# A change to a kernel

A Trainium2 kernel in raw Bass. Each change is traced through the code before it is run; then its result is given, and at the end why.

## The inputs

The reference program's inputs, by name, type and shape:

~~~text
x: float32 [3125, 128]
src: int32 [103125]
dst: int32 [103125]
edge_attr_4: float32 [103125, 4]
edge_weight: float32 [103125]
L0_gnn_W1: float32 [128, 128]
L0_gnn_as1: float32 [4, 32]
L0_gnn_ad1: float32 [4, 32]
L0_gnn_b1: float32 [128]
L0_gnn_W2: float32 [128, 128]
L0_gnn_as2: float32 [4, 32]
L0_gnn_ad2: float32 [4, 32]
L0_gnn_b2: float32 [128]
L0_gnn_W3: float32 [128, 512]
L0_gnn_as3: float32 [4, 128]
L0_gnn_ad3: float32 [4, 128]
L0_gnn_b3: float32 [128]
L1_gnn_w1: float32 [128, 512]
L1_gnn_b1: float32 [512]
L1_gnn_w2: float32 [512, 128]
L1_gnn_b2: float32 [128]
L1_gnn_gamma: float32 [128]
L1_gnn_beta: float32 [128]
L2_gnn_Wk: float32 [6, 128, 128]
L2_gnn_bk: float32 [6, 128]
L2_gnn_bias: float32 [128]
L3_gnn_W_edge: float32 [4, 128, 128]
L3_gnn_b_edge: float32 [4, 128]
L3_gnn_W_ih: float32 [384, 128]
L3_gnn_W_hh: float32 [384, 128]
L3_gnn_b_ih: float32 [384]
L3_gnn_b_hh: float32 [384]
~~~

## The kernel

This version passes the check below. Parts that the changes do not touch are left out, as marked.

~~~python
from contextlib import ExitStack
import concourse.bass as bass
from concourse import mybir
from concourse.alu_op_type import AluOpType as ALU
F32 = mybir.dt.float32
F16 = mybir.dt.float16
BF16 = mybir.dt.bfloat16
I32 = mybir.dt.int32
ACT = mybir.ActivationFunctionType
AX = mybir.AxisListType.X
N = 3125
NB = 25
NP = NB * 128
E = 103125
EC = 808
EP = EC * 128
SLACK = 384
D = 128
H = 4
NT = 7
BIG = -3.0e38
SC = 4096.0
GR = 2
GRG = 4
NW = 13
NXT = 49
GEN = [128, 128, 128, 128, 128, 128, 32]
LNEPS = 1e-5
def tile_w(j):
    return min(512, NP - 512 * j)
class Queues:
    def __init__(self, nc, ctx):
        self.nc, self.ctx = nc, ctx
        self.q = {e: [] for e in ("pe", "dve", "act", "pool", "sp")}
        self.n = {}
        self.sem = {}
        self.own = {}
        self.pre = ""
        self.flag = {}
        self.per = {}
        self.it = None
    def _sem(self, name):
        if name not in self.sem:
            self.sem[name] = self.ctx.enter_context(self.nc.semaphore(f"s_{name}"))
            self.n[name] = 0
            self.own[name] = self.pre
        return self.sem[name]
    def wait(self, e, *tokens):
        most = {}
        flat = list(tokens)
        while flat:
            t = flat.pop(0)
            if isinstance(t, list):
                flat = t + flat
            elif t is not None:
                most[t[0]] = max(t[1], most.get(t[0], 0))
        for name, v in most.items():
            self.q[e].append(lambda eng, name=name, v=v: eng.wait_ge(
                self.sem[name], self.it * self.per[name] + v if name in self.per else v))
    def op(self, e, fn, *tokens):
        self.wait(e, *tokens)
        name = self.pre + e
        s = self._sem(name)
        self.n[name] += 1
        self.q[e].append(lambda eng: fn(eng).then_inc(s, 1))
        return (name, self.n[name])
    def raw(self, e, fn, *tokens):
        self.wait(e, *tokens)
        self.q[e].append(fn)
    def dma(self, e, sem, out, in_, *tokens):
        sem = self.pre + sem
        s = self._sem(sem)
        self.wait(e, *tokens)
        self.n[sem] += 16
        get = lambda a: a() if callable(a) else a
        self.q[e].append(lambda eng: eng.dma_start(get(out), get(in_)).then_inc(s, 16))
        return (sem, self.n[sem])
    def now(self):
        return [(k, v) for k, v in self.n.items() if v and self.own[k] == self.pre]
    def barrier(self, engines=None):
        now = self.now()
        for e in engines or self.q:
            self.wait(e, now)
    def general(self, build, pre="g_", flag="edges"):
        now = self.now()
        outer, self.q = self.q, {e: [] for e in self.q}
        for e in self.q:
            self.wait(e, now)
        was, self.pre = self.pre, pre
        build()
        self.barrier()
        self.pre = was
        inner, self.q = self.q, outer
        def branch(e):
            def emit(eng):
                with eng.If(self.flag[flag, e] != 0):
                    for fn in inner[e]:
                        fn(eng)
            return emit
        for e in self.q:
            self.q[e].append(branch(e))
# ... lines 102 to 107 left out
        turn = {k: v for k, v in self.now()}
        self.pre = was
        inner, self.q = self.q, outer
        def run(e):
            def emit(eng):
                self.per = turn
                with eng.Fori(0, count) as it:
                    self.it = it
                    for fn in inner[e]:
                        fn(eng)
                self.per = {}
            return emit
        def after(name, v):
            return lambda eng: eng.wait_ge(self.sem[name], v)
# ... lines 122 to 128 left out
    def emit(self, e, eng):
        for fn in self.q[e]:
            fn(eng)
def gnn_kernel(nc, x, src, dst, bnd, attr, ew,
# ... lines 133 to 136 left out
    P = Queues(nc, ctx)
# ... lines 138 to 141 left out
    sp = lambda sem, o, i, *w: P.dma("sp", sem, o, i, *w)
    def sb(name, shape, dt=F32, c=ctx):
        return c.enter_context(nc.sbuf_tensor(name, shape, dt))
    def dram(name, shape, dt):
        return nc.dram_tensor(name, shape, dt).ap()
    AT = [dram(f"AT{j}", (128, 4 * NB, tile_w(j)), F16) for j in range(NT)]
    AC = dram("AC", (NB, 128, NP), F16)
    AT2 = [dram(f"ATL{j}", (128, 4 * NB, tile_w(j)), F16) for j in range(NT)]
    AC2 = dram("ACL", (NB, 128, NP), F16)
    KT_D = dram("KTAB", (EP + SLACK, 4), F32)
    WS_D = dram("WSUM", (NW * 256,), F32)
    PS = ctx.enter_context(nc.psum_tensor("PS", [128, 8, 512], F32))
    PST = PS[:, 4:8, :].bitcast(F16)
    ident = sb("ident", [128, 128])
    identh = sb("identh", [128, 128], F16)
    io_i = sb("io_i", [128, 400], I32)
    ioh = sb("ioh", [128, 400], F16)
    iof = sb("iof", [128, 128])
    thr_i = sb("thr_i", [128, NW], I32)
    thr = sb("thr", [128, NW])
    thr25 = sb("thr25", [128, NW])
    thr100 = sb("thr100", [128, NW])
    epst = sb("epst", [128, 1])
    xr = sb("xr", [128, NB, D])
    net = sb("net", [128, 2 * NB])
    wmin = sb("wmin", [128, 4])
    flag = sb("flag", [128, 5])
    flag_i = sb("flag_i", [128, 2], I32)
    range_i = sb("range_i", [128, 3], I32)
    c0 = pool(lambda g: g.memset(ident[:], 1.0))
    t_id = pool(lambda g: g.affine_select(out=ident[:], in_=ident[:], compare_op=ALU.is_equal, fill=0.0,
                                          base=0, pattern=[[-1, 128]], channel_multiplier=1), c0)
    t_io = pool(lambda g: g.iota(io_i[:], pattern=[[1, 400]], base=0, channel_multiplier=0))
    t_th = pool(lambda g: g.iota(thr_i[:], pattern=[[256, NW]], base=0, channel_multiplier=GR))
    t_ep = dve(lambda v: v.memset(epst[:], LNEPS))
    t_idh = dve(lambda v: v.tensor_copy(identh[:], ident[:]), t_id)
    t_ioh = dve(lambda v: v.tensor_copy(ioh[:], io_i[:]), t_io)
    t_iof = dve(lambda v: v.tensor_copy(iof[:], io_i[:, 0:128]), t_io)
    t_thr = dve(lambda v: v.tensor_copy(thr[:], thr_i[:]), t_th)
    t_25 = dve(lambda v: v.tensor_scalar(thr25[:], thr[:], 25.0, None, ALU.mult), t_thr)
    t_100 = dve(lambda v: v.tensor_scalar(thr100[:], thr[:], 100.0, None, ALU.mult), t_thr)
    t_xz = dve(lambda v: v.memset(xr[:, NB - 1, :], 0.0))
    pa = ExitStack()
    lo_f = sb("lo_f", [128, EC], F32, pa)
    hi_f = sb("hi_f", [128, EC], F32, pa)
    w3 = sb("w3", [128, EC, 3], BF16, pa)
    KW = sb("KW", [128, NW, 3, 128], F32, pa)
# ... lines 189 to 219 left out
    t_a = sp("att", att[:], attr.rearrange("(p i) t -> p i t", p=128))
# ... lines 221 to 230 left out
    dst_r = dst[0:EP].rearrange("(c e) -> c e", e=128)
    def gather(sem, o, tab, ix, *w):
        s = P._sem(sem)
        P.wait("pool", *w)
        P.n[sem] += 16
        P.q["pool"].append(lambda g: g.indirect_dma_start(
            out=o, out_offset=None, in_=tab,
            in_offset=bass.IndirectOffsetOnAxis(ap=ix, axis=0)).then_inc(s, 16))
        return (sem, P.n[sem])
# ... lines 240 to 281 left out
    t2 = []
# ... lines 283 to 289 left out
    t1 = dve(lambda v: v.tensor_scalar(nbt[:], win2[:, :, 0, 127], 100.0 * GR, None, ALU.is_lt), t2)
    t1 = dve(lambda v: v.tensor_reduce(flag[:, 1:2], nbt[:], AX, ALU.max), t1)
# ... lines 292 to 294 left out
    t = dve(lambda v: v.tensor_copy(flag_i[:], flag[:, 3:5]), t)
    def load_flag(name, tile, col, *w):
        def emit_on(e):
            def emit(eng):
                P.flag[name, e] = eng.value_load(tile[0:1, col:col + 1], min_val=0, max_val=1)
            return emit
        for e in P.q:
            P.raw(e, emit_on(e), *w)
# ... lines 303 to 323 left out
    P.barrier()
    pb.close()
    pc = ExitStack()
    ST = [sb(f"ST{i}", [128, 5 * NB, 256], F16, pc) for i in range(2)]
    OM = [sb(f"OM{i}", [128, GR, 5 * NB], F16, pc) for i in range(6)]
    OL = [sb(f"OL{i}", [128, 128], F16, pc) for i in range(6)]
    WS = [sb(f"WS{i}", [128, 128], BF16, pc) for i in range(16)]
    HT = [sb(f"HT{i}", [128, 8, NB], BF16, pc) for i in range(2)]
    WH = [sb(f"WH{i}", [128, 8, 3, NB], BF16, pc) for i in range(3)]
    NG = NP // GR
    NBT = EC // 8
    t_ws = {}
    t_we = {}
    def deg_hot(i):
        c8 = slice(8 * i, 8 * i + 8)
        t = dve(lambda v: v.tensor_tensor(HT[i % 2][:], iof[:, 0:NB].unsqueeze(1).broadcast_to([128, 8, NB]),
                                          hi_f[:, c8].unsqueeze(2).broadcast_to([128, 8, NB]), ALU.is_equal),
                t_ws.get((i - 2, "w")))
        for a in range(3):
            t_ws[i, "w"] = pool(lambda g, a=a: g.tensor_tensor(
                WH[i % 3][:, :, a, :], HT[i % 2][:], w3[:, c8, a].unsqueeze(2).broadcast_to([128, 8, NB]),
                ALU.mult), t, t_we.get(i - 3))
        for c in range(8):
            t_ws[i, c] = pool(lambda g, c=c: g.tensor_scalar(
                WS[8 * (i % 2) + c][:], iof[:], lo_f[:, 8 * i + c:8 * i + c + 1], None, ALU.is_equal),
                t_we.get(i - 2))
    def deg_sum(i):
        for c in range(8):
            t_we[i] = pe(lambda p, c=c: p.matmul(
                PS[:, 3, 0:3 * NB], WS[8 * (i % 2) + c][:], WH[i % 3][:, c].rearrange("p a h -> p (a h)"),
                start=(i == 0 and c == 0), stop=(i == NBT - 1 and c == 7)), t_ws[i, c], t_ws[i, "w"])
    t_pc = {}
    ev = {}
    st_dma = {}
    pair = lambda a, w: a[:, 0:GR * w].rearrange("p (d c) -> p d c", d=GR)
    for g in range(NG):
        k, gl = divmod(g, 128)
        s2 = k % 2
        b = (g // 2) % 3
        sl = g % 6
        if g % 15 == 0 and g // 15 <= NBT:
            if g // 15 < NBT:
                deg_hot(g // 15)
            if g:
                deg_sum(g // 15 - 1)
        dve(lambda v, sl=sl, k=k, gl=gl: v.tensor_scalar(
            OM[sl][:, :, 0:4 * NB], pair(ioh, 4 * NB), KW[:, k, 0, gl:gl + 1], None, ALU.is_equal),
            t_pc.get(g - 6))
        dve(lambda v, sl=sl, k=k, gl=gl: v.tensor_scalar(
            OM[sl][:, :, 4 * NB:5 * NB], pair(ioh, NB), KW[:, k, 1, gl:gl + 1], None, ALU.is_equal))
        t = dve(lambda v, sl=sl, k=k, gl=gl: v.tensor_scalar(
            OL[sl][:], ioh[:, 0:128], KW[:, k, 2, gl:gl + 1], None, ALU.is_equal))
        t_pc[g] = pe(lambda p, sl=sl, b=b, g=g: p.matmul(
            PS[:, b, 250 * (g % 2):250 * (g % 2) + 250], OL[sl][:], OM[sl].rearrange("p d c -> p (d c)"),
            start=True, stop=True), t, ev.get(g // 2 - 3) if g % 2 == 0 else None)
        if g % 2:
            col = GR * (gl - 1)
            ev[g // 2] = act(lambda s, s2=s2, b=b, col=col: s.copy(
                ST[s2][:, :, col:col + 2 * GR], PS[:, b, 0:500].rearrange("p (d c) -> p c d", d=2 * GR)),
                t_pc[g], st_dma.get(k - 2) if col == 0 else None)
        if gl == 127 or g == NG - 1:
            wd = GR * (gl + 1)
            n0 = 256 * k
            tA = sp(f"st{s2}", AT[n0 // 512][:, :, n0 % 512:n0 % 512 + wd], ST[s2][:, 0:4 * NB, 0:wd], ev[g // 2])
            for db in range(wd // 128):
                c = slice(128 * db, 128 * db + 128)
                td = pool(lambda q, s2=s2, r=4 * NB + 2 * k + db, c=c: q.tensor_tensor(
                    ST[s2][:, r, c], ST[s2][:, r, c], identh[:], ALU.add), ev[g // 2])
            tC = sp(f"sc{s2}", AC[:, :, n0:n0 + wd].rearrange("h l d -> l h d"), ST[s2][:, 4 * NB:5 * NB, 0:wd], td)
            st_dma[k] = [tA, tC]
    t = dve(lambda v: v.tensor_reduce(net[:, 0:NB], PS[:, 3, 0:3 * NB].rearrange("p (a h) -> p h a", a=3), AX,
                                      ALU.add), t_we[NBT - 1])
    P.barrier()
    pc.close()
    pa.close()
    def general_build():
        q = ExitStack()
# ... lines 401 to 405 left out
        KD = sb("KD", [128, NXT, 3], F32, q)
        OG = sb("OG", [128, NXT, 628], F16, q)
        tot = sb("tot", [128, 500], F32, q)
        part = sb("part", [128, 2, 500], F16, q)
# ... lines 410 to 415 left out
        t1 = pool(lambda g: g.iota(kxi[:, 1, :], pattern=[[0, NB]], base=0, channel_multiplier=1))
# ... lines 417 to 426 left out
        for j in range(NT):
# ... lines 428 to 459 left out
            def count(p, j=j, s_ohm=s_ohm, s_mm=s_mm):
                with p.Fori(0, GEN[j]) as g:
                    with p.Fori(0, nx // NXT) as b:
                        p.wait_ge(s_ohm, g * (nx // NXT) + b + 1)
                        for c in range(NXT):
                            mm = p.matmul(PS[:, 0, 0:500], OG[:, c, 500:628], OG[:, c, 0:500],
                                          start=(c == 0), stop=(c == NXT - 1))
                        mm.then_inc(s_mm, 1)
            def store(a, j=j, s_cut=s_cut, s_st=s_st):
                a.sem_inc(s_st, 1)
                with a.Fori(0, GEN[j]) as g:
                    a.wait_ge(s_cut, g + 1)
                    for i, (ta, tc) in enumerate(((AT[j], AC), (AT2[j], AC2))):
                        a.dma_start(ta[:, :, bass.ds(g * GRG, GRG)],
                                    part[:, i, 0:400].rearrange("p (c d) -> p c d", d=GRG)).then_inc(s_st, 16)
                        a.dma_start(tc[:, :, bass.ds(g * GRG + 512 * j, GRG)].rearrange("h l d -> l h d"),
                                    part[:, i, 400:500].rearrange("p (c d) -> p c d", d=GRG)).then_inc(s_st, 16)
                    a.wait_ge(s_st, g * 64 + 65)
            P.barrier()
# ... lines 479 to 486 left out
        t1 = dve(lambda v: v.tensor_scalar(dpi[:, 1, :], dpi[:, 0, :], 7, None, ALU.logical_shift_right), t)
        t1 = dve(lambda v: v.tensor_copy(dpl[:, 1, :], dpi[:, 1, :]), t1)
        t1 = dve(lambda v: v.tensor_scalar(dpi[:, 0, :], dpi[:, 0, :], 127, None, ALU.bitwise_and), t1)
        dve(lambda v: v.tensor_copy(dpl[:, 0, :], dpi[:, 0, :]), t1)
        dve(lambda v: v.memset(net[:, NB:2 * NB], 0.0))
        def into():
            for c in range(8):
                col = lambda a, c=c: a[:, bass.ds(P.it * 8 + c, 1)]
                dve(lambda v, c=c, col=col: v.tensor_tensor(
                    wsd[:, c, :], iof[:], col(dpl[:, 0, :]).broadcast_to([128, 128]), ALU.is_equal))
                t = dve(lambda v, c=c, col=col: v.tensor_tensor(
                    wsh[:, c, :], iof[:, 0:NB], col(dpl[:, 1, :]).broadcast_to([128, NB]), ALU.is_equal))
                t = dve(lambda v, c=c, col=col: v.tensor_tensor(
                    wsh[:, c, :], wsh[:, c, :], col(kall[:, 0:EC, 3]).broadcast_to([128, NB]), ALU.mult), t)
                tm = pe(lambda p, c=c: p.matmul(PS[:, 0, 0:NB], wsd[:, c, :], wsh[:, c, :],
                                                start=(c == 0), stop=(c == 7)), t)
            dve(lambda v: v.tensor_tensor(net[:, NB:2 * NB], net[:, NB:2 * NB], PS[:, 0, 0:NB], ALU.add), tm)
# ... lines 504 to 509 left out
    def to_cols(rows, dst_T, *w):
        last = {}
        for j in range(NT):
            for q in range(tile_w(j) // 128):
                t = pe(lambda p, j=j, q=q: p.transpose(PS[:, j % 4, 128 * q:128 * q + 128],
                                                       rows[:, 4 * j + q, :], ident[:]),
                       *w, last.get(j - 4))
            last[j] = act(lambda s, j=j: s.copy(dst_T[:, 512 * j:512 * j + tile_w(j)],
                                                PS[:, j % 4, 0:tile_w(j)]), t)
        return last[NT - 1]
    def layernorm(rows, t1, t2, *w):
        m, r = t2[:, 0, :], t2[:, 1, :]
        bc = lambda a: a.unsqueeze(2).broadcast_to([128, NB, D])
        t = dve(lambda v: v.tensor_reduce(m, rows[:], AX, ALU.add), *w)
        t = dve(lambda v: v.tensor_scalar(m, m, 1.0 / D, None, ALU.mult), t)
        t = dve(lambda v: v.tensor_tensor(rows[:], rows[:], bc(m), ALU.subtract), t)
        t = act(lambda s: s.square(t1[:], rows[:]), t)
        t = dve(lambda v: v.tensor_reduce(r, t1[:], AX, ALU.add), t)
        t = act(lambda s: s.activation(r, r, ACT.Sqrt, bias=epst[:], scale=1.0 / D), t)
        t = dve(lambda v: v.reciprocal(r, r), t)
        return dve(lambda v: v.tensor_tensor(rows[:], rows[:], bc(r), ALU.mult), t)
    to_cols(xr, hA)
    P.barrier()
    SMAX = 16384.0
    STEP = 2.0 ** 60
    def gat(l, hin, hout, W, a_s, a_d, bias):
        last = l == 3
        C = 128 if last else 32
        C1 = C + 1
        F = H * C
# ... lines 540 to 545 left out
        G = sb(f"G{l}", [128, 16], F32, g)
# ... lines 547 to 551 left out
        else:
            Y = sb(f"Y{l}", [128, NB, H, 4 * C1], F16, m)
# ... lines 554 to 561 left out
        ab = sb(f"ab{l}", [128, 2, F], F32, u)
# ... lines 563 to 603 left out
        t1 = dve(lambda v: v.tensor_reduce(red[:, 0:4], acol[:, :, 0:4].rearrange("p k h -> p h k"), AX, ALU.max),
                 t_ac)
# ... lines 606 to 682 left out
        if last:
            NM = 6
            Mb = [hout[:, 512 * i:512 * i + 512] for i in range(NM)]
            rc = sb("rc3", [128, 4], F32, m)
        else:
            NM = 8
# ... lines 689 to 806 left out
        def exact():
# ... lines 808 to 811 left out
            SG = sb(f"sg{l}", [128, NB, 128], F16, q)
            ct = sb(f"ct{l}", [128, NP], F32, q)
            T = hout
            U = sb(f"U{l}", [128, NP], F32, q)
            cur = sb(f"cu{l}", [128, 8], F32, q)
            sm = sb(f"sm{l}", [128, 4], F32, q)
            def zeros():
                zer = SG.rearrange("p a b -> p (a b)")
                t = dve(lambda v: v.memset(zer, 0.0))
                for k in range(NB):
                    sp("z", AC2[k], zer, t)
# ... lines 823 to 913 left out
    def split(rows, hi, lo, *w):
        t = act(lambda s: s.mul(hi[:], rows[:], SC), *w)
        return dve(lambda v: v.scalar_tensor_tensor(out=lo[:], in0=rows[:], scalar=SC, in1=hi[:],
                                                    op0=ALU.mult, op1=ALU.subtract), t)
    q = ExitStack()
    hh = [sb(f"hh{i}", [128, NB, D], F16, pd) for i in range(2)]
    hl = [sb(f"hl{i}", [128, NB, D], F16, pd) for i in range(2)]
# ... lines 921 to 937 left out
    first = t_xT
    for k in range(NB):
        tc = sp(f"cf{k % 4}", Cf[k % 4][:], AC[k], free.get(k - 4))
        for a, part in enumerate((hh[0], hl[0])):
# ... lines 942 to 947 left out
    def rest1():
        t = None
        for k in range(NB):
            tc = sp("cf", Cf[0][:], AC2[k], t)
            for part in (hh[0], hl[0]):
                for j in range(NT):
                    t = pe(lambda p, k=k, j=j, part=part: p.matmul(
                        PS[:, j, 0:tile_w(j)], part[:, k, :], Cf[0][:, 512 * j:512 * j + tile_w(j)],
                        start=False, stop=True, skip_group_check=True), tc)
# ... lines 957 to 959 left out
        wd = tile_w(j)
# ... lines 961 to 968 left out
        wd = tile_w(j)
        nb = wd // 128
# ... lines 971 to 977 left out
        for qq in range(nb):
# ... lines 979 to 1023 left out
    t1 = dve(lambda v: v.tensor_tensor(scl[:], net[:, 0:NB], net[:, NB:2 * NB], ALU.subtract))
# ... lines 1025 to 1028 left out
        nb = min(2, NB - 2 * j)
        for qq in range(nb):
# ... lines 1031 to 1034 left out
        psv = PS[:, 4 + j % 4, 0:256 * nb].rearrange("p (k a o) -> p k a o", a=2, o=128)
        ks = slice(2 * j, 2 * j + nb)
        t2 = dve(lambda v, psv=psv, ks=ks, nb=nb: v.tensor_tensor(
            t2x[:, ks, :], psv[:, :, 1, :], scl[:, ks].unsqueeze(2).broadcast_to([128, nb, 128]), ALU.mult),
            t, t_sc)
# ... lines 1040 to 1045 left out
    P.barrier()
    q.close()
    q = ExitStack()
    wer = sb("wer", [128, 4, 128], F32, q)
    weT = sb("weT", [128, 4, 128], F32, q)
    wir = sb("wir", [128, 2, 3, 128], F32, q)
    wgT = sb("wgT", [128, 2, 3, 128], F32, q)
    bet = sb("bet", [4, 128], F32, q)
    bi = sb("bi", [128, 2, 3], F32, q)
    brz = sb("brz", [128, 2], F32, q)
    sel = sb("sel", [128, 4, 4], F16, q)
    cnt = sb("cnt", [4, NP], F32, q)
    hN = [hT, hB]
    Ab = [sb(f"Ab{i}", [128, NB, 512], F16, q) for i in range(3)]
    ub = [sb(f"ub{i}", [128, 512], F32, q) for i in range(2)]
    mrf = mr.rearrange("p k d -> p (k d)")
    aT, rg, zg, hnb, ng, dd = (mrf[:, 512 * i:512 * i + 512] for i in range(6))
    sp("l3w", wer[:], We.rearrange("t o d -> o t d"))
    sp("l3w", wir[:, 0], Wih.rearrange("(g o) d -> o g d", o=128))
    sp("l3w", wir[:, 1], Whh.rearrange("(g o) d -> o g d", o=128))
    sp("l3w", bet[:], be)
    sp("l3w", bi[:, 0, :], bih)
    t_l3 = sp("l3w", bi[:, 1, :], bhh)
    for i in range(4):
        t = pe(lambda p, i=i: p.transpose(PS[:, 0, 128 * i:128 * i + 128], wer[:, i, :], ident[:]), t_l3)
    act(lambda s: s.copy(weT.rearrange("p t o -> p (t o)"), PS[:, 0, :]), t)
    for a in range(2):
        for i in range(3):
            t = pe(lambda p, a=a, i=i: p.transpose(PS[:, 1 + a, 128 * i:128 * i + 128], wir[:, a, i, :], ident[:]),
                   t_l3)
        t_wg = act(lambda s, a=a: s.copy(wgT[:, a].rearrange("p g o -> p (g o)"), PS[:, 1 + a, 0:384]), t)
    t_brz = dve(lambda v: v.tensor_tensor(brz[:], bi[:, 0, 0:2], bi[:, 1, 0:2], ALU.add), t_l3)
    t = dve(lambda v: v.memset(sel[:], 0.0))
    for i in range(4):
        t_sel = dve(lambda v, i=i: v.memset(sel[:, i, i:i + 1], 1.0), t)
    P.barrier()
    split(xr, hh[0], hl[0])
    to_cols(xr, hT)
    P.barrier()
    n = 0
    a_free = {}
    u_ev = {}
    nu = 0
    t_h = None
    for step in range(4):
        cur, nxt = hN[step % 2], hN[1 - step % 2]
        sh, sl = hh[step % 2], hl[step % 2]
        nh, nl = hh[1 - step % 2], hl[1 - step % 2]
        for j in range(NT):
            wd = tile_w(j)
            cs = slice(512 * j, 512 * j + wd)
            for ty in range(4):
                ab = Ab[n % 3]
                ta = sp(f"ab{n % 3}", ab[:, :, 0:wd], AT[j][:, NB * ty:NB * ty + NB, :], a_free.get(n - 3))
                ubank = nu % 2
                for k in range(NB):
                    for a, part in enumerate((sh, sl)):
                        t = pe(lambda p, ab=ab, k=k, part=part, wd=wd, ubank=ubank, a=a: p.matmul(
                            PS[:, ubank, 0:wd], part[:, k, :], ab[:, k, 0:wd],
                            start=(k == 0 and a == 0), stop=(k == NB - 1 and a == 1)),
                            ta if k == 0 and a == 0 else None, t_h if k == 0 and a == 0 else None,
                            u_ev.get(nu - 2) if k == 0 and a == 0 else None)
                tu = t
                if step == 0:
                    for k in range(NB):
                        t = pe(lambda p, ab=ab, k=k, ty=ty, wd=wd: p.matmul(
                            PS[0:4, 7, 0:wd], sel[:, ty, :], ab[:, k, 0:wd],
                            start=(k == 0 and ty == 0), stop=(k == NB - 1 and ty == 3)),
                            t_sel, u_ev.get("cnt"))
                a_free[n] = t
                def rest3(step=step, j=j, ty=ty, wd=wd, ubank=ubank, sh=sh, sl=sl, ab=Ab[(n + 1) % 3]):
                    ta = sp("ab", ab[:, :, 0:wd], AT2[j][:, NB * ty:NB * ty + NB, :])
                    for k in range(NB):
                        for part in (sh, sl):
                            pe(lambda p, k=k, part=part: p.matmul(
                                PS[:, ubank, 0:wd], part[:, k, :], ab[:, k, 0:wd],
                                start=False, stop=True, skip_group_check=True), ta)
                        if step == 0:
                            pe(lambda p, k=k: p.matmul(
                                PS[0:4, 7, 0:wd], sel[:, ty, :], ab[:, k, 0:wd],
                                start=False, stop=True, skip_group_check=True), ta)
                P.general(rest3)
                n += 1
                u_ev[nu] = act(lambda s, nu=nu, ubank=ubank, wd=wd: s.mul(
                    ub[nu % 2][:, 0:wd], PS[:, ubank, 0:wd], 1.0 / SC), tu, u_ev.get(("w", nu - 2)))
                if step == 0 and ty == 3:
                    u_ev["cnt"] = act(lambda s, cs=cs, wd=wd: s.copy(cnt[:, cs], PS[0:4, 7, 0:wd]), t)
                u_ev[("w", nu)] = pe(lambda p, nu=nu, ty=ty, wd=wd: p.matmul(
                    PS[:, 2, 0:wd], weT[:, ty, :], ub[nu % 2][:, 0:wd], start=(ty == 0), stop=False),
                    u_ev[nu], u_ev.get("a") if ty == 0 else None)
                nu += 1
            t = pe(lambda p, cs=cs, wd=wd: p.matmul(PS[:, 2, 0:wd], bet[:], cnt[:, cs], start=False, stop=True),
                   u_ev.get("cnt"))
            t_a = act(lambda s, wd=wd: s.copy(aT[:, 0:wd], PS[:, 2, 0:wd]), t, u_ev.get("gi"))
            u_ev["a"] = t_a
            gw = u_ev.get("g")
            for i in range(2):
                pe(lambda p, i=i, wd=wd: p.matmul(PS[:, 3 + i, 0:wd], wgT[:, 0, i, :], aT[:, 0:wd],
                                                  start=True, stop=False), t_a, gw)
                t = pe(lambda p, i=i, wd=wd, cur=cur, cs=cs: p.matmul(
                    PS[:, 3 + i, 0:wd], wgT[:, 1, i, :], cur[:, cs], start=False, stop=True))
                if i == 0:
                    t_r = t
                else:
                    t_z = t
            t_in = pe(lambda p, wd=wd: p.matmul(PS[:, 5, 0:wd], wgT[:, 0, 2, :], aT[:, 0:wd],
                                                start=True, stop=True))
            t_hn = pe(lambda p, wd=wd, cur=cur, cs=cs: p.matmul(PS[:, 6, 0:wd], wgT[:, 1, 2, :], cur[:, cs],
                                                                start=True, stop=True))
            u_ev["gi"] = t_hn
            t_r = act(lambda s, wd=wd: s.activation(rg[:, 0:wd], PS[:, 3, 0:wd], ACT.Sigmoid, bias=brz[:, 0:1]), t_r)
            t_z = act(lambda s, wd=wd: s.activation(zg[:, 0:wd], PS[:, 4, 0:wd], ACT.Sigmoid, bias=brz[:, 1:2]),
                      t_z, u_ev.get("h"))
            t = dve(lambda v, wd=wd: v.scalar_tensor_tensor(
                out=hnb[:, 0:wd], in0=PS[:, 6, 0:wd], scalar=bi[:, 1, 2:3], in1=rg[:, 0:wd],
                op0=ALU.add, op1=ALU.mult), t_hn, t_r)
            t = dve(lambda v, wd=wd: v.tensor_tensor(hnb[:, 0:wd], PS[:, 5, 0:wd], hnb[:, 0:wd], ALU.add), t)
            u_ev["g"] = [t, t_z]
            t_n = act(lambda s, wd=wd: s.activation(ng[:, 0:wd], hnb[:, 0:wd], ACT.Tanh, bias=bi[:, 0, 2:3]),
                      t, u_ev.get("h"))
            t = dve(lambda v, wd=wd, cur=cur, cs=cs: v.tensor_tensor(dd[:, 0:wd], cur[:, cs], ng[:, 0:wd],
                                                                     ALU.subtract), t_n)
            t = dve(lambda v, wd=wd: v.tensor_tensor(dd[:, 0:wd], dd[:, 0:wd], zg[:, 0:wd], ALU.mult), t, t_z)
            t = dve(lambda v, wd=wd, nxt=nxt, cs=cs: v.tensor_tensor(nxt[:, cs], dd[:, 0:wd], ng[:, 0:wd],
                                                                     ALU.add), t)
            u_ev["h"] = t
            nb = wd // 128
            for qq in range(nb):
                t1 = pe(lambda p, qq=qq, nxt=nxt, j=j: p.transpose(
                    PS[:, 7, 128 * qq:128 * qq + 128],
                    nxt[:, 512 * j + 128 * qq:512 * j + 128 * qq + 128], ident[:]), t, u_ev.get("tr"),
                    u_ev.get("cnt"))
            psv = PS[:, 7, 0:wd].rearrange("p (k c) -> p k c", c=128)
            if step < 3:
                t2 = act(lambda s, nh=nh, j=j, nb=nb, psv=psv: s.mul(nh[:, 4 * j:4 * j + nb, :], psv, SC), t1)
                t3 = dve(lambda v, nh=nh, nl=nl, j=j, nb=nb, psv=psv: v.scalar_tensor_tensor(
                    out=nl[:, 4 * j:4 * j + nb, :], in0=psv, scalar=SC, in1=nh[:, 4 * j:4 * j + nb, :],
                    op0=ALU.mult, op1=ALU.subtract), t2)
            else:
                t3 = dve(lambda v, j=j, nb=nb, psv=psv: v.tensor_tensor(
                    xr[:, 4 * j:4 * j + nb, :], xr[:, 4 * j:4 * j + nb, :], psv, ALU.add), t1)
            u_ev["tr"] = t3
            u_ev["cnt"] = t3 if step == 0 else u_ev.get("cnt")
        t_h = t3
    t = layernorm(xr, ln1, ln2, t3)
    sp("out", out[0:128 * (NB - 1), :].rearrange("(b p) d -> p b d", p=128), xr[:, 0:NB - 1, :], t)
    t = sp("out", out[128 * (NB - 1):N, :], xr[0:N - 128 * (NB - 1), NB - 1, :])
    P.wait("sp", t)
    q.close()
    pd.close()
    block = ctx.enter_context(nc.Block())
    @block.sync
    def _(eng):
        P.emit("sp", eng)
    @block.gpsimd
    def _(eng):
        P.emit("pool", eng)
    @block.scalar
    def _(eng):
        P.emit("act", eng)
    @block.vector
    def _(eng):
        P.emit("dve", eng)
    @block.tensor
    def _(eng):
        P.emit("pe", eng)
    ctx.close()
_INS = ["x", "src", "dst", "bnd", "edge_attr_4", "edge_weight",
# ... lines 1214 to 1221 left out
    def pad(v, fill):
        o = np.full((EP,) + v.shape[1:], fill, v.dtype)
        o[:E] = v
        return o
# ... lines 1226 to 1234 left out
def kernel(**inputs):
# ... lines 1236 to 1240 left out
    for name in _INS:
        arrays[f"in_{name}"] = a[name]
        args.append(nc.dram_tensor(f"in_{name}", a[name].shape, mybir.dt.from_np(a[name].dtype),
                                   kind="ExternalInput").ap())
    args.append(nc.dram_tensor("out_0", (N, D), F32, kind="ExternalOutput").ap())
# ... lines 1246 to 1249 left out
~~~

## The check

Each version is built for the chip and then run in the instruction-level simulator with its race detector on. The run must end, and the outputs must be finite and agree with the reference within bounds. A version can fail by a data race, a semaphore race, a deadlock, NaN or inf, wrong values, a read of memory that it has not written, or a refusal by the build. The simulator fills memory that was never written with NaN and refuses most reads of bytes that still belong to an earlier tile. The race detector takes semaphore waits and drains, with what follows from them, as order. Queue order serves between TensorE's matmuls and transposes, except in the row-tile case below; on another engine it does not order a compute instruction's write after an earlier compute instruction's read, whatever the distance. It also counts as data races, when nothing orders them, two engines on one PSUM bank and 32-partition quadrant, reads included; two matmuls from different row tiles of one tiling mode into one bank and quadrant; and two Pool instructions in which different Q7 cores both read or both write the same 16 partitions, the cores being counted from each operand's start partition. A wait on an engine's compute instruction covers its earlier compute instructions. Most reads of SBUF or PSUM bytes last written under another tensor's name are refused, padding included.

## Change 1, to the kernel above

~~~diff
--- before.py
+++ after.py
@@ -150,6 +150,7 @@
     AC2 = dram("ACL", (NB, 128, NP), F16)
     KT_D = dram("KTAB", (EP + SLACK, 4), F32)
     WS_D = dram("WSUM", (NW * 256,), F32)
+    CNT_D = dram("TCNT", (4, NP), F32)
     PS = ctx.enter_context(nc.psum_tensor("PS", [128, 8, 512], F32))
     PST = PS[:, 4:8, :].bitcast(F16)
     ident = sb("ident", [128, 128])
@@ -162,6 +163,7 @@
     thr25 = sb("thr25", [128, NW])
     thr100 = sb("thr100", [128, NW])
     epst = sb("epst", [128, 1])
+    sel = sb("sel", [128, 4, 4], F16)
     xr = sb("xr", [128, NB, D])
     net = sb("net", [128, 2 * NB])
     wmin = sb("wmin", [128, 4])
@@ -180,6 +182,9 @@
     t_thr = dve(lambda v: v.tensor_copy(thr[:], thr_i[:]), t_th)
     t_25 = dve(lambda v: v.tensor_scalar(thr25[:], thr[:], 25.0, None, ALU.mult), t_thr)
     t_100 = dve(lambda v: v.tensor_scalar(thr100[:], thr[:], 100.0, None, ALU.mult), t_thr)
+    t = dve(lambda v: v.memset(sel[:], 0.0))
+    for i in range(4):
+        dve(lambda v, i=i: v.memset(sel[:, i, i:i + 1], 1.0), t)
     t_xz = dve(lambda v: v.memset(xr[:, NB - 1, :], 0.0))
     pa = ExitStack()
     lo_f = sb("lo_f", [128, EC], F32, pa)
@@ -330,8 +335,18 @@
     WS = [sb(f"WS{i}", [128, 128], BF16, pc) for i in range(16)]
     HT = [sb(f"HT{i}", [128, 8, NB], BF16, pc) for i in range(2)]
     WH = [sb(f"WH{i}", [128, 8, 3, NB], BF16, pc) for i in range(3)]
+    CS = [sb(f"CS{i}", [4, 256], F32, pc) for i in range(2)]
     NG = NP // GR
     NBT = EC // 8
+    t_cs = {}
+    def type_sum(k, c, wd):
+        t = t_cs[k, "p"] = pe(lambda p: p.matmul(
+            PS[0:4, 4 + k % 2, 0:wd], sel[:, c // NB, :], ST[k % 2][:, c, 0:wd],
+            start=(c == 0), stop=(c == 4 * NB - 1)), ev_k[k] if c == 0 else None, t_cs.get(k - 2) if c == 0 else None)
+        if c == 4 * NB - 1:
+            t = act(lambda s: s.copy(CS[k % 2][:, 0:wd], PS[0:4, 4 + k % 2, 0:wd]), t, t_cs.get((k - 2, "d")))
+            t_cs[k] = t
+            t_cs[k, "d"] = sp("cs", CNT_D[:, 256 * k:256 * k + wd], CS[k % 2][:, 0:wd], t)
     t_ws = {}
     t_we = {}
     def deg_hot(i):
@@ -354,6 +369,7 @@
                 start=(i == 0 and c == 0), stop=(i == NBT - 1 and c == 7)), t_ws[i, c], t_ws[i, "w"])
     t_pc = {}
     ev = {}
+    ev_k = {}
     st_dma = {}
     pair = lambda a, w: a[:, 0:GR * w].rearrange("p (d c) -> p d c", d=GR)
     for g in range(NG):
@@ -376,14 +392,18 @@
         t_pc[g] = pe(lambda p, sl=sl, b=b, g=g: p.matmul(
             PS[:, b, 250 * (g % 2):250 * (g % 2) + 250], OL[sl][:], OM[sl].rearrange("p d c -> p (d c)"),
             start=True, stop=True), t, ev.get(g // 2 - 3) if g % 2 == 0 else None)
+        if k and gl < (50 if k == NW - 1 else 100):
+            for c in [gl] if k < NW - 1 else [2 * gl, 2 * gl + 1]:
+                type_sum(k - 1, c, 256)
         if g % 2:
             col = GR * (gl - 1)
             ev[g // 2] = act(lambda s, s2=s2, b=b, col=col: s.copy(
                 ST[s2][:, :, col:col + 2 * GR], PS[:, b, 0:500].rearrange("p (d c) -> p c d", d=2 * GR)),
-                t_pc[g], st_dma.get(k - 2) if col == 0 else None)
+                t_pc[g], [st_dma.get(k - 2), t_cs.get(k - 2)] if col == 0 else None)
         if gl == 127 or g == NG - 1:
             wd = GR * (gl + 1)
             n0 = 256 * k
+            ev_k[k] = ev[g // 2]
             tA = sp(f"st{s2}", AT[n0 // 512][:, :, n0 % 512:n0 % 512 + wd], ST[s2][:, 0:4 * NB, 0:wd], ev[g // 2])
             for db in range(wd // 128):
                 c = slice(128 * db, 128 * db + 128)
@@ -391,6 +411,8 @@
                     ST[s2][:, r, c], ST[s2][:, r, c], identh[:], ALU.add), ev[g // 2])
             tC = sp(f"sc{s2}", AC[:, :, n0:n0 + wd].rearrange("h l d -> l h d"), ST[s2][:, 4 * NB:5 * NB, 0:wd], td)
             st_dma[k] = [tA, tC]
+    for c in range(4 * NB):
+        type_sum(NW - 1, c, GR * 64)
     t = dve(lambda v: v.tensor_reduce(net[:, 0:NB], PS[:, 3, 0:3 * NB].rearrange("p (a h) -> p h a", a=3), AX,
                                       ALU.add), t_we[NBT - 1])
     P.barrier()
@@ -1053,7 +1075,6 @@
     bet = sb("bet", [4, 128], F32, q)
     bi = sb("bi", [128, 2, 3], F32, q)
     brz = sb("brz", [128, 2], F32, q)
-    sel = sb("sel", [128, 4, 4], F16, q)
     cnt = sb("cnt", [4, NP], F32, q)
     hN = [hT, hB]
     Ab = [sb(f"Ab{i}", [128, NB, 512], F16, q) for i in range(3)]
@@ -1075,118 +1096,152 @@
                    t_l3)
         t_wg = act(lambda s, a=a: s.copy(wgT[:, a].rearrange("p g o -> p (g o)"), PS[:, 1 + a, 0:384]), t)
     t_brz = dve(lambda v: v.tensor_tensor(brz[:], bi[:, 0, 0:2], bi[:, 1, 0:2], ALU.add), t_l3)
-    t = dve(lambda v: v.memset(sel[:], 0.0))
-    for i in range(4):
-        t_sel = dve(lambda v, i=i: v.memset(sel[:, i, i:i + 1], 1.0), t)
     P.barrier()
     split(xr, hh[0], hl[0])
     to_cols(xr, hT)
     P.barrier()
-    n = 0
-    a_free = {}
-    u_ev = {}
-    nu = 0
-    t_h = None
-    for step in range(4):
-        cur, nxt = hN[step % 2], hN[1 - step % 2]
-        sh, sl = hh[step % 2], hl[step % 2]
-        nh, nl = hh[1 - step % 2], hl[1 - step % 2]
+    t_cnt = sp("l3c", cnt[:], CNT_D)
+    def count_types():
+        e = None
         for j in range(NT):
             wd = tile_w(j)
-            cs = slice(512 * j, 512 * j + wd)
-            for ty in range(4):
-                ab = Ab[n % 3]
-                ta = sp(f"ab{n % 3}", ab[:, :, 0:wd], AT[j][:, NB * ty:NB * ty + NB, :], a_free.get(n - 3))
-                ubank = nu % 2
-                for k in range(NB):
-                    for a, part in enumerate((sh, sl)):
-                        t = pe(lambda p, ab=ab, k=k, part=part, wd=wd, ubank=ubank, a=a: p.matmul(
-                            PS[:, ubank, 0:wd], part[:, k, :], ab[:, k, 0:wd],
-                            start=(k == 0 and a == 0), stop=(k == NB - 1 and a == 1)),
-                            ta if k == 0 and a == 0 else None, t_h if k == 0 and a == 0 else None,
-                            u_ev.get(nu - 2) if k == 0 and a == 0 else None)
-                tu = t
-                if step == 0:
+            first = True
+            for tab in (AT, AT2):
+                for ty in range(4):
+                    ta = sp("ab", Ab[0][:, :, 0:wd], tab[j][:, NB * ty:NB * ty + NB, :], e)
                     for k in range(NB):
-                        t = pe(lambda p, ab=ab, k=k, ty=ty, wd=wd: p.matmul(
-                            PS[0:4, 7, 0:wd], sel[:, ty, :], ab[:, k, 0:wd],
-                            start=(k == 0 and ty == 0), stop=(k == NB - 1 and ty == 3)),
-                            t_sel, u_ev.get("cnt"))
-                a_free[n] = t
-                def rest3(step=step, j=j, ty=ty, wd=wd, ubank=ubank, sh=sh, sl=sl, ab=Ab[(n + 1) % 3]):
-                    ta = sp("ab", ab[:, :, 0:wd], AT2[j][:, NB * ty:NB * ty + NB, :])
-                    for k in range(NB):
-                        for part in (sh, sl):
-                            pe(lambda p, k=k, part=part: p.matmul(
-                                PS[:, ubank, 0:wd], part[:, k, :], ab[:, k, 0:wd],
-                                start=False, stop=True, skip_group_check=True), ta)
-                        if step == 0:
-                            pe(lambda p, k=k: p.matmul(
-                                PS[0:4, 7, 0:wd], sel[:, ty, :], ab[:, k, 0:wd],
-                                start=False, stop=True, skip_group_check=True), ta)
-                P.general(rest3)
-                n += 1
-                u_ev[nu] = act(lambda s, nu=nu, ubank=ubank, wd=wd: s.mul(
-                    ub[nu % 2][:, 0:wd], PS[:, ubank, 0:wd], 1.0 / SC), tu, u_ev.get(("w", nu - 2)))
-                if step == 0 and ty == 3:
-                    u_ev["cnt"] = act(lambda s, cs=cs, wd=wd: s.copy(cnt[:, cs], PS[0:4, 7, 0:wd]), t)
-                u_ev[("w", nu)] = pe(lambda p, nu=nu, ty=ty, wd=wd: p.matmul(
-                    PS[:, 2, 0:wd], weT[:, ty, :], ub[nu % 2][:, 0:wd], start=(ty == 0), stop=False),
-                    u_ev[nu], u_ev.get("a") if ty == 0 else None)
-                nu += 1
-            t = pe(lambda p, cs=cs, wd=wd: p.matmul(PS[:, 2, 0:wd], bet[:], cnt[:, cs], start=False, stop=True),
-                   u_ev.get("cnt"))
-            t_a = act(lambda s, wd=wd: s.copy(aT[:, 0:wd], PS[:, 2, 0:wd]), t, u_ev.get("gi"))
-            u_ev["a"] = t_a
-            gw = u_ev.get("g")
-            for i in range(2):
-                pe(lambda p, i=i, wd=wd: p.matmul(PS[:, 3 + i, 0:wd], wgT[:, 0, i, :], aT[:, 0:wd],
-                                                  start=True, stop=False), t_a, gw)
-                t = pe(lambda p, i=i, wd=wd, cur=cur, cs=cs: p.matmul(
-                    PS[:, 3 + i, 0:wd], wgT[:, 1, i, :], cur[:, cs], start=False, stop=True))
-                if i == 0:
-                    t_r = t
-                else:
-                    t_z = t
-            t_in = pe(lambda p, wd=wd: p.matmul(PS[:, 5, 0:wd], wgT[:, 0, 2, :], aT[:, 0:wd],
-                                                start=True, stop=True))
-            t_hn = pe(lambda p, wd=wd, cur=cur, cs=cs: p.matmul(PS[:, 6, 0:wd], wgT[:, 1, 2, :], cur[:, cs],
-                                                                start=True, stop=True))
-            u_ev["gi"] = t_hn
-            t_r = act(lambda s, wd=wd: s.activation(rg[:, 0:wd], PS[:, 3, 0:wd], ACT.Sigmoid, bias=brz[:, 0:1]), t_r)
-            t_z = act(lambda s, wd=wd: s.activation(zg[:, 0:wd], PS[:, 4, 0:wd], ACT.Sigmoid, bias=brz[:, 1:2]),
-                      t_z, u_ev.get("h"))
-            t = dve(lambda v, wd=wd: v.scalar_tensor_tensor(
-                out=hnb[:, 0:wd], in0=PS[:, 6, 0:wd], scalar=bi[:, 1, 2:3], in1=rg[:, 0:wd],
-                op0=ALU.add, op1=ALU.mult), t_hn, t_r)
-            t = dve(lambda v, wd=wd: v.tensor_tensor(hnb[:, 0:wd], PS[:, 5, 0:wd], hnb[:, 0:wd], ALU.add), t)
-            u_ev["g"] = [t, t_z]
-            t_n = act(lambda s, wd=wd: s.activation(ng[:, 0:wd], hnb[:, 0:wd], ACT.Tanh, bias=bi[:, 0, 2:3]),
-                      t, u_ev.get("h"))
-            t = dve(lambda v, wd=wd, cur=cur, cs=cs: v.tensor_tensor(dd[:, 0:wd], cur[:, cs], ng[:, 0:wd],
-                                                                     ALU.subtract), t_n)
-            t = dve(lambda v, wd=wd: v.tensor_tensor(dd[:, 0:wd], dd[:, 0:wd], zg[:, 0:wd], ALU.mult), t, t_z)
-            t = dve(lambda v, wd=wd, nxt=nxt, cs=cs: v.tensor_tensor(nxt[:, cs], dd[:, 0:wd], ng[:, 0:wd],
-                                                                     ALU.add), t)
-            u_ev["h"] = t
-            nb = wd // 128
-            for qq in range(nb):
-                t1 = pe(lambda p, qq=qq, nxt=nxt, j=j: p.transpose(
-                    PS[:, 7, 128 * qq:128 * qq + 128],
-                    nxt[:, 512 * j + 128 * qq:512 * j + 128 * qq + 128], ident[:]), t, u_ev.get("tr"),
-                    u_ev.get("cnt"))
-            psv = PS[:, 7, 0:wd].rearrange("p (k c) -> p k c", c=128)
-            if step < 3:
-                t2 = act(lambda s, nh=nh, j=j, nb=nb, psv=psv: s.mul(nh[:, 4 * j:4 * j + nb, :], psv, SC), t1)
-                t3 = dve(lambda v, nh=nh, nl=nl, j=j, nb=nb, psv=psv: v.scalar_tensor_tensor(
-                    out=nl[:, 4 * j:4 * j + nb, :], in0=psv, scalar=SC, in1=nh[:, 4 * j:4 * j + nb, :],
-                    op0=ALU.mult, op1=ALU.subtract), t2)
+                        e = pe(lambda p, k=k, ty=ty, wd=wd, first=first: p.matmul(
+                            PS[0:4, 7, 0:wd], sel[:, ty, :], Ab[0][:, k, 0:wd], start=first, stop=True,
+                            skip_group_check=True), ta, e if first else None)
+                        first = False
+            e = act(lambda s, j=j, wd=wd: s.copy(cnt[:, 512 * j:512 * j + wd], PS[0:4, 7, 0:wd]), e)
+    P.general(count_types)
+    a_free, u_ev, w_ev, t_ab = {}, {}, {}, {}
+    t_blk = {}
+    gru = {}
+    def accum(step, j, ty, ks):
+        n = 4 * (NT * step + j) + ty
+        wd = tile_w(j)
+        ab = Ab[n % 3]
+        if n not in t_ab:
+            t_ab[n] = sp(f"ab{n % 3}", ab[:, :, 0:wd], AT[j][:, NB * ty:NB * ty + NB, :], a_free.get(n - 3))
+        for k in ks:
+            for a, part in enumerate((hh[step % 2], hl[step % 2])):
+                a_free[n] = pe(lambda p, k=k, part=part, a=a: p.matmul(
+                    PS[:, n % 2, 0:wd], part[:, k, :], ab[:, k, 0:wd],
+                    start=(k == 0 and a == 0), stop=(k == NB - 1 and a == 1), skip_group_check=True),
+                    t_ab[n] if k == ks[0] else None, u_ev.get(n - 2) if k == 0 else None,
+                    t_blk.get((step, k // 4)) if a == 0 and (k % 4 == 0 or k == ks[0]) else None)
+    def close(step, j, ty):
+        n = 4 * (NT * step + j) + ty
+        wd = tile_w(j)
+        def rest3():
+            ab = Ab[(n + 2) % 3]
+            ta = sp("ab", ab[:, :, 0:wd], AT2[j][:, NB * ty:NB * ty + NB, :])
+            for k in range(NB):
+                for part in (hh[step % 2], hl[step % 2]):
+                    pe(lambda p, k=k, part=part: p.matmul(
+                        PS[:, n % 2, 0:wd], part[:, k, :], ab[:, k, 0:wd],
+                        start=False, stop=True, skip_group_check=True), ta)
+        P.general(rest3)
+        u_ev[n] = act(lambda s: s.mul(ub[n % 2][:, 0:wd], PS[:, n % 2, 0:wd], 1.0 / SC),
+                      a_free[n], w_ev.get(n - 2))
+    def weigh(step, j, ty):
+        n = 4 * (NT * step + j) + ty
+        wd = tile_w(j)
+        w_ev[n] = pe(lambda p: p.matmul(PS[:, 2, 0:wd], weT[:, ty, :], ub[n % 2][:, 0:wd],
+                                        start=(ty == 0), stop=False),
+                     u_ev[n], gru.get("a") if ty == 0 else None)
+    def gates_in(step, j):
+        wd = tile_w(j)
+        cs = slice(512 * j, 512 * j + wd)
+        t = pe(lambda p: p.matmul(PS[:, 2, 0:wd], bet[:], cnt[:, cs], start=False, stop=True), t_cnt)
+        gru["a"] = act(lambda s: s.copy(aT[:, 0:wd], PS[:, 2, 0:wd]), t, gru.get("gi"))
+    def gates(step, j):
+        wd = tile_w(j)
+        cs = slice(512 * j, 512 * j + wd)
+        cur, nxt = hN[step % 2], hN[1 - step % 2]
+        t_rz = []
+        for i in range(2):
+            pe(lambda p, i=i: p.matmul(PS[:, 3 + i, 0:wd], wgT[:, 1, i, :], cur[:, cs], start=True, stop=False),
+               gru.get("g"))
+            t_rz.append(pe(lambda p, i=i: p.matmul(PS[:, 3 + i, 0:wd], wgT[:, 0, i, :], aT[:, 0:wd],
+                                                   start=False, stop=True), gru["a"]))
+        t_hn = pe(lambda p: p.matmul(PS[:, 6, 0:wd], wgT[:, 1, 2, :], cur[:, cs], start=True, stop=True))
+        t_in = pe(lambda p: p.matmul(PS[:, 5, 0:wd], wgT[:, 0, 2, :], aT[:, 0:wd], start=True, stop=True))
+        gru["gi"] = t_in
+        t_r = act(lambda s: s.activation(rg[:, 0:wd], PS[:, 3, 0:wd], ACT.Sigmoid, bias=brz[:, 0:1]), t_rz[0])
+        t_z = act(lambda s: s.activation(zg[:, 0:wd], PS[:, 4, 0:wd], ACT.Sigmoid, bias=brz[:, 1:2]),
+                  t_rz[1], gru.get("h"))
+        t = dve(lambda v: v.scalar_tensor_tensor(out=hnb[:, 0:wd], in0=PS[:, 6, 0:wd], scalar=bi[:, 1, 2:3],
+                                                 in1=rg[:, 0:wd], op0=ALU.add, op1=ALU.mult), t_hn, t_r)
+        t = dve(lambda v: v.tensor_tensor(hnb[:, 0:wd], PS[:, 5, 0:wd], hnb[:, 0:wd], ALU.add), t, t_in)
+        gru["g"] = [t, t_z]
+        t_n = act(lambda s: s.activation(ng[:, 0:wd], hnb[:, 0:wd], ACT.Tanh, bias=bi[:, 0, 2:3]), t, gru.get("h"))
+        t = dve(lambda v: v.tensor_tensor(dd[:, 0:wd], cur[:, cs], ng[:, 0:wd], ALU.subtract), t_n)
+        t = dve(lambda v: v.tensor_tensor(dd[:, 0:wd], dd[:, 0:wd], zg[:, 0:wd], ALU.mult), t, t_z)
+        gru["h"] = dve(lambda v: v.tensor_tensor(nxt[:, cs], dd[:, 0:wd], ng[:, 0:wd], ALU.add), t)
+    def turn(step, j):
+        nxt = hN[1 - step % 2]
+        nh, nl = hh[1 - step % 2], hl[1 - step % 2]
+        wd = tile_w(j)
+        nb = wd // 128
+        for d in range(nb):
+            t1 = pe(lambda p, d=d: p.transpose(PS[:, 7, 128 * d:128 * d + 128],
+                                               nxt[:, 512 * j + 128 * d:512 * j + 128 * d + 128], ident[:]),
+                    gru["h"], gru.get("tr"))
+        psv = PS[:, 7, 0:wd].rearrange("p (k c) -> p k c", c=128)
+        ks = slice(4 * j, 4 * j + nb)
+        if step < 3:
+            t2 = act(lambda s: s.mul(nh[:, ks, :], psv, SC), t1)
+            t3 = dve(lambda v: v.scalar_tensor_tensor(out=nl[:, ks, :], in0=psv, scalar=SC, in1=nh[:, ks, :],
+                                                      op0=ALU.mult, op1=ALU.subtract), t2)
+        else:
+            t3 = dve(lambda v: v.tensor_tensor(xr[:, ks, :], xr[:, ks, :], psv, ALU.add), t1)
+        gru["tr"] = t_blk[step + 1, j] = t3
+    every = list(range(NB))
+    before = None
+    for step in range(4):
+        for j in range(NT):
+            if before and j == 0:
+                accum(step, 0, 0, every[0:6])
+                weigh(*before, 3)
+                gates_in(*before)
+                accum(step, 0, 0, every[6:12])
+                gates(*before)
+                accum(step, 0, 0, every[12:24])
+                turn(*before)
+                accum(step, 0, 1, every[0:24])
+                accum(step, 0, 0, every[24:])
+                close(step, 0, 0)
+                accum(step, 0, 1, every[24:])
+                close(step, 0, 1)
+                weigh(step, 0, 0)
             else:
-                t3 = dve(lambda v, j=j, nb=nb, psv=psv: v.tensor_tensor(
-                    xr[:, 4 * j:4 * j + nb, :], xr[:, 4 * j:4 * j + nb, :], psv, ALU.add), t1)
-            u_ev["tr"] = t3
-            u_ev["cnt"] = t3 if step == 0 else u_ev.get("cnt")
-        t_h = t3
+                accum(step, j, 0, every)
+                close(step, j, 0)
+                if before:
+                    weigh(*before, 3)
+                    gates_in(*before)
+                accum(step, j, 1, every)
+                close(step, j, 1)
+                weigh(step, j, 0)
+                if before:
+                    gates(*before)
+            accum(step, j, 2, every)
+            close(step, j, 2)
+            weigh(step, j, 1)
+            if before and j:
+                turn(*before)
+            accum(step, j, 3, every)
+            close(step, j, 3)
+            weigh(step, j, 2)
+            before = (step, j)
+    weigh(*before, 3)
+    gates_in(*before)
+    gates(*before)
+    turn(*before)
+    t3 = gru["tr"]
     t = layernorm(xr, ln1, ln2, t3)
     sp("out", out[0:128 * (NB - 1), :].rearrange("(b p) d -> p b d", p=128), xr[:, 0:NB - 1, :], t)
     t = sp("out", out[128 * (NB - 1):N, :], xr[0:N - 128 * (NB - 1), NB - 1, :])
~~~

### Trace

1. Hunks, in order.
 - `CNT_D`: new DRAM [4, 3200] F32.
 - `sel`: moved from the late stack `q` to `ctx`, with its memsets now at the start.
 - `CS`: two [4, 256] F32 buffers; `type_sum` uses PSUM banks 4 and 5, `ST`, semaphore `cs`, and PE, ACT and SP.
 - Block loop: PE gets `type_sum(k - 1, ...)`; the ACT copy into `ST` gets the extra token `t_cs.get(k - 2)`; a tail does block 12.
 - Late stage: `cnt` is loaded from `CNT_D` (`l3c`); `count_types` recomputes it under the general flag.
 - Step loop: rewritten as `accum`, `close`, `weigh`, `gates_in`, `gates`, `turn`. It uses banks 0/1 for accumulation, 2 for messages, 3 to 6 for gates and 7 for transposes.

2. `sel`. Who writes it before the first read? The full memset gives token `t`, the four 1.0 memsets wait on it, and `P.barrier()` before `pc` makes PE wait for DVE. The stationary slice is [128, 4] F16 and the moving slice [128, 256] F16, so the output is [4, 256] in one bank, which is legal. Growth is 32 bytes for `sel` and 2 KiB for `CS`; the stack total cannot be formed from the printed lines.

3. Trip counts. NG = 1600 and 1600 / 128 = 12.5, so k runs 0..12. For k = 1..11, gl < 100 gives c = 0..99 of block k-1. At k = 12, gl runs 0..63 and gl < 50 gives pairs 0..99 of block 11. The tail sums block 12 at width 128 = `GR * 64`. Every c // 25 is a type 0..3, and columns 256k match `n0`. The counts are right.

4. `ST` sharing. Could PE read a row while Pool adds `identh`? Pool writes r = 100 + 2k + db, and PE reads c < 100: disjoint. PE's first read waits `ev_k[k]`, the last ACT copy of the block, which covers the earlier ones. Overwriting for block k waits `t_cs.get(k - 2)`, the ACT evacuation that follows all PE reads of block k-2; it was queued at gl = 99 of block k-1 (gl = 49 twice for the last trip). It is thus already ahead on the ACT queue, so there is no cycle.

5. Banks 4 and 5. Other matmuls of this stage use banks 0..2 and 3. PE's c = 0 into bank 4 + k % 2 waits `t_cs.get(k - 2)`, the ACT read of the same bank. PE on block k and ACT on block k-1 are on different banks. No collision.

6. `CS` and semaphore `cs`. The lines are `t = act(... copy(CS[k % 2] ...), t, t_cs.get((k - 2, "d")))` and `t_cs[k, "d"] = sp("cs", CNT_D[...], CS[k % 2]..., t)`. There are two slots but one semaphore name, so tokens run ("cs", 16), ("cs", 32), ("cs", 48), ...
 - k = 0: ACT copies with no `cs` wait; SP issues D0, token 16.
 - k = 1: `(-1, "d")` is None, so again no `cs` wait; SP issues D1, token 32, after the copy alone.
 - k = 2: ACT waits cs >= 16, meant for D0.
 Is D1 ordered after D0's completion? D1's only token is copy 1 on ACT. Copy 1 waits PE, and PE's c = 0 waited `ev_k[1]` and None. The `ST` guards wait `st0`/`st1` and `sc0`/`sc1`, never `cs`. Nothing waits for D0 before D1 is issued, so both can be in flight together, and no token orders D1's increments after D0's.

7. Does queue order close it? Both come from SP. The Trainium skill's page "DMA: Bandwidth & Descriptors" says completion is not FIFO per issuing engine, and warns that two DMAs in flight on one semaphore let a later one's early increments satisfy a wait meant for the earlier; it asks for one semaphore per in-flight slot. So increments of D1 can meet the wait for D0. A middle trip, k = 7: the wait is cs >= 96 for D5 (token 96), D6 (token 112) is unobserved, and copy 6 waited only D4. The same holds at k = 12. About a block of work separates the two DMAs in time, but the detector does not take that distance as order. This is a wait that different increments can meet, and no printed line closes it.

8. The same wait guards the memory: copy 2 overwrites `CS[0]`, which D0 reads. At the last trip, if part of D11's increments filled the count, copy 12's write to `CS[0]` is unordered with D10's read. This is a consequence of the same ambiguity; the semaphore fault comes with the wait itself.

9. `CNT_D` reading. The stage-end `P.barrier()` waits the total of `cs`, where all thirteen must have landed, so `l3c` reads completed bytes. `gates_in` waits `t_cnt`. Under the flag, `count_types` first waits everything, each DMA waits the last PE or ACT reader, and the inner barrier covers `cnt`.

10. `accum` buffers. `n` starts at 0; slot n % 3 waits `a_free[n - 3]`, final by then. At a step change, say n = 28: `accum` on 28 and 29 hold slots 1 and 2 and banks 0 and 1. Their k = 0 waits are `u_ev[26]` and `u_ev[27]`, both closed. `close` 28 uses `Ab[(n + 2) % 3]` = slot 0, whose last readers were tile 27. Loading of `ab` has one semaphore per slot, each reuse ordered through PE.

11. Early start of the next step. k = 0..23 need blocks 0..5 of the new `hh`; `turn(step, 5)` was called in tile 6, so `t_blk` holds them. k = 24 runs only after `turn(*before)` set block 6, and waits it. Correct.

12. `ub` and bank 2. `close` 28 waits `w_ev[26]`, `close` 29 waits `w_ev[27]` from `weigh(*before, 3)`. `weigh(step, 0, 0)` restarts bank 2 after waiting `gru["a"]`. ACT's `aT` overwrite waits `gru["gi"]`, now `t_in`, the last reader on PE.

13. `gates`. Banks 3 to 6 wait `gru["g"]`, covering DVE and ACT readers. `t_r` reaches the previous `rg` reader through PE; `zg` and `ng` wait `gru["h"]`; bank 5 is read after `t_in`. `cur` was seen by PE in an earlier `turn`. In `turn`, bank 7 waits `gru["tr"]`, and `nh` is written after PE's older reads. All closed.

14. Weighing. Values, banks and the rewritten loop hold. The standing fault is `cs`: one semaphore for two rotating slots, waited at intermediate values from k = 2 on with the next DMA unordered against the one awaited. It arises early in the run and on the fast path. Forecast: a semaphore race at ACT's wait for `cs`. The remaining doubt is whether the detector treats same-queue DMA increments as ordered.

Verdict before the run: it fails with a semaphore race (chance of passing: 17 in 100).

### Result

The version failed with a semaphore race.

~~~text
SemaphoreRace: Activation (I-19030) waits for semaphore $117 s_cs >= 16, which can be met by SP (I-109) (incremented it to 16) and also by SP (I-115) (incremented it to 32): on hardware the wait may pass after either.
~~~

## Trying a fix

Steps 6 and 7 already found this fault. `Activation (I-19030)` is the copy of k = 2 waiting for `s_cs >= 16`; `SP (I-109)` is D0, reaching 16, and `SP (I-115)` is D1, reaching 32 with no order after D0. Each `CS` slot needs its own semaphore.

~~~diff
--- before.py
+++ after.py
@@ -347,5 +347,5 @@
             t = act(lambda s: s.copy(CS[k % 2][:, 0:wd], PS[0:4, 4 + k % 2, 0:wd]), t, t_cs.get((k - 2, "d")))
             t_cs[k] = t
-            t_cs[k, "d"] = sp("cs", CNT_D[:, 256 * k:256 * k + wd], CS[k % 2][:, 0:wd], t)
+            t_cs[k, "d"] = sp(f"cs{k % 2}", CNT_D[:, 256 * k:256 * k + wd], CS[k % 2][:, 0:wd], t)
     t_ws = {}
     t_we = {}
~~~

D2 raises `cs0` only after copy 2, and copy 2 waits for `cs0` at 16, so D2 cannot meet that wait; every later pair in a slot repeats this order, and `cs1` does the same for odd blocks. The stage-end barrier covers both totals, seven DMAs on `cs0` and six on `cs1`. The cost is one more semaphore and no memory. A second fault in the rewritten step loop, hidden so far, is the main remaining risk. Chance of passing: 87 in 100.

The patched version passed the check.

The run confirms the cure for the paths that the check took; the patched version was not run on a chip. Each `CS` slot now has its own semaphore, so the next store on it follows a copy that waited for the previous one. Both stores may still be in flight together, and nothing of the change is given up; the cost is one more semaphore. The printed lines show no other place to mend.

## Why change 1 failed

The deciding rule is in the message and in the Trainium skill's page "DMA: Bandwidth & Descriptors": completion is not FIFO per issuing engine, so a wait for the first of two DMAs in flight on one semaphore can be met by increments of the other. Before the change there was no `CS` and no `cs`: ACT copied the counts straight into `cnt`, ordered by engine tokens, and the existing drains of `ST` already used `st{s2}` and `sc{s2}`.

A chip is exposed too. By that page a four-partition HWDGE store uses at most four engines, and at least 12 of its 16 increments come at once; with the stores of blocks 10 and 11 in flight, `cs` can reach the awaited count before block 10's has read `CS[0]`, which copy 12 then overwrites. This was not run on a chip; the gap of about a block should make it rare.

The trace in hindsight. Step 6 decided it, by listing which tokens each copy and store really waits for; step 7 rejected SP queue order. Step 4 has a small false remark: "gl = 49 twice for the last trip". At k = 12, gl = 49 issues c = 98 and c = 99, and only c = 99 queues the copy, so once; that copy belongs to block 11 and guards no reuse of `ST`. The result settles the closing doubt: the detector does not take the completion increments of these two DMAs as ordered by the queue that issued them. Step 8's overwrite of `CS[0]` by copy 12 is the same fault's consequence and is gone in the patched version. That version's pass also bears out steps 9 to 13 for the paths that the check ran; nothing printed shows whether it took the flagged branches, `count_types` and `rest3`.

To carry over. When an added double buffer is drained by DMAs, check whether both slots share one semaphore that is waited at intermediate values. If the next DMA can be issued before the awaited one is observed complete, the wait is ambiguous.
